# A change to a kernel

A Trainium2 kernel in Tile for eight cores. Each change is traced through the code before it is run; then its result is given, and at the end why.

## The inputs

From the reference program:

~~~python
kernel_name = 'mk_xattn_seq_d2_seqx_r4_8bc5f0'
~~~

The reference program's inputs, by name, type and shape, before any split over the cores:

~~~text
x: bfloat16 [16, 112, 256]
ctx_768: bfloat16 [16, 375, 192]
L0_xattn_ln1_g: bfloat16 [4, 256]
L0_xattn_ln1_b: bfloat16 [4, 256]
L0_xattn_w_qkv: bfloat16 [4, 256, 3072]
L0_xattn_w_sa_o: bfloat16 [4, 1024, 256]
L0_xattn_b_sa_o: bfloat16 [4, 256]
L0_xattn_ln2_g: bfloat16 [4, 256]
L0_xattn_ln2_b: bfloat16 [4, 256]
L0_xattn_w_q: bfloat16 [4, 256, 1024]
L0_xattn_w_kv: bfloat16 [4, 192, 2048]
L0_xattn_w_ca_o: bfloat16 [4, 1024, 256]
L0_xattn_b_ca_o: bfloat16 [4, 256]
L0_xattn_ln3_g: bfloat16 [4, 256]
L0_xattn_ln3_b: bfloat16 [4, 256]
L0_xattn_w_ff1: bfloat16 [4, 256, 1024]
L0_xattn_b_ff1: bfloat16 [4, 1024]
L0_xattn_w_ff2: bfloat16 [4, 1024, 256]
L0_xattn_b_ff2: bfloat16 [4, 256]
L1_xattn_W_proj: bfloat16 [192, 256]
L1_xattn_b_proj: bfloat16 [256]
L1_xattn_g_state: bfloat16 [256]
L1_xattn_beta_state: bfloat16 [256]
L1_xattn_g_input: bfloat16 [256]
L1_xattn_beta_input: bfloat16 [256]
L1_xattn_g_out: bfloat16 [256]
L1_xattn_beta_out: bfloat16 [256]
L1_xattn_W_u: bfloat16 [512, 256]
L1_xattn_b_u: bfloat16 [256]
L1_xattn_W_r: bfloat16 [512, 256]
L1_xattn_b_r: bfloat16 [256]
L1_xattn_W_n: bfloat16 [512, 256]
L1_xattn_b_n: bfloat16 [256]
~~~

## The kernel

This version passes the check below.

~~~python
import concourse.bass as bass
from concourse import mybir
from concourse.masks import make_identity
F = mybir.dt.float32
B = mybir.dt.bfloat16
AF = mybir.ActivationFunctionType
ALU = mybir.AluOpType
DEPTH, NB, N, S, D, CT, H, DH, MLP = 4, 2, 112, 375, 256, 192, 16, 64, 1024
INNER = H * DH
CH = 125
PADQ = 16
EPS = 1e-5
HP, LP = 60, -200
RLO, RHI = 1e-15, 1e15
def input_shard_spec():
    m = ("core_a", "core_b", "hbm")
    return {"x": (m, None, None), "ctx_768": (m, None, None)}
class Rot:
    def __init__(self, tiles):
        self.t, self.i = tiles, -1
    def next(self):
        self.i += 1
        return self.t[self.i % len(self.t)]
def kernel(tc, ins, outs):
    nc = tc.nc
    out = outs[0]
    L0 = lambda k: ins["L0_xattn_" + k]
    L1 = lambda k: ins["L1_xattn_" + k]
    kp = tc.sbuf_pool(name="keep", bufs=1)
    with kp as kp:
        K = {}
        with tc.sbuf_pool(name="const", bufs=1) as cp, tc.sbuf_pool(name="wp", bufs=1) as wp, \
                tc.sbuf_pool(name="wk", bufs=2) as wk, tc.psum_pool(name="ps", bufs=1) as pp:
            fast(tc, ins, L0, L1, K, kp, cp, wp, wk, pp)
        bad = nc.values_load(K["flag"][0:1, 0:1])
        with tc.If(bad != 0, preferred_fallthrough_block=False):
            with tc.sbuf_pool(name="sw", bufs=1) as wp, tc.sbuf_pool(name="sk", bufs=2) as wk, \
                    tc.psum_pool(name="sps", bufs=2) as pp:
                slow(tc, ins, L0, L1, K, wp, wk, pp)
        res, every = K["res"], K["every"]
        with tc.collective(replica_groups=[list(range(8))], shared_outs=[every[:]], sems=1) as cc:
            (recv,) = cc.sems
            cc.remote_dma_broadcast_einops(every[:], res[:].rearrange("p b d -> p (b d)"), remote_sem=recv, repeat="R p f -> S p R f")
            cc.wait_inc(recv, 16, acquire=[every[:]])
        nc.sync.dma_start(out=out.rearrange("(r b) n d -> n r b d", b=NB), in_=every[:].rearrange("p r (b d) -> p r b d", b=NB))
def fast(tc, ins, L0, L1, K, kp, cp, wp, wk, pp):
        nc = tc.nc
        def s_t():
            return pp.tile([128, 512], F, name="sc", tag="sc", bufs=3)
        def mm_t():
            return pp.tile([128, 512], F, name="ch", tag="ch", bufs=3)
        def f_t():
            return pp.tile([128, 512], F, name="fl", tag="fl", bufs=2)
        def o_t(shape, dt=F):
            return pp.tile(shape, dt, name="ch", tag="ch", bufs=3)
        ident = K["ident"] = kp.tile([128, 128], B, name="ident")
        make_identity(nc, ident[:])
        warm = kp.tile([1, 1], F, name="warm")
        nc.vector.memset(warm[:], 0.0)
        nc.scalar.activation(warm[:], warm[:], AF.Exp)
        mhalf = K["mhalf"] = kp.tile([128, 1], F, name="mhalf")
        nc.gpsimd.memset(mhalf[:], -0.5)
        xr0 = K["xr0"] = kp.tile([N, NB, D], B, name="xr0")
        cx = cp.tile([CH, NB, 3, CT], B, name="cx")
        nc.sync.dma_start(out=xr0[:], in_=ins["x"].rearrange("b n d -> n b d"))
        nc.sync.dma_start(out=cx[:, 0], in_=ins["ctx_768"][0].rearrange("(c p) d -> p c d", p=CH))
        lnp = [("ln1_g", 8), ("ln1_b", 8)]
        rest = [("ln2_g", 8), ("ln2_b", 8), ("ln3_g", 8), ("ln3_b", 8), ("b_ff1", 32), ("b_proj", 2), ("g_state", 2),
                ("beta_state", 2), ("g_input", 2), ("beta_input", 2), ("b_r", 2)]
        pidx = {}
        def load_rows(ks, name):
            n = sum(c for _, c in ks)
            prow = cp.tile([n, 128], B, name="prow" + name)
            pt = kp.tile([128, n], F, name="par" + name)
            r = 0
            for k, c in ks:
                src = L0(k).rearrange("l (k p) -> (l k) p", p=128) if c >= 8 else L1(k).rearrange("(k p) -> k p", p=128)
                nc.sync.dma_start(out=prow[r:r + c, :], in_=src)
                pidx[k] = (pt, r)
                r += c
            return prow, pt, n
        def turn_rows(prow, pt, n):
            tp = o_t([128, 128], B)
            nc.tensor.transpose(tp[:, 0:n], prow[:], ident[0:n, 0:n])
            nc.vector.tensor_copy(pt[:], tp[:, 0:n])
        def pcol(k, i, n=1):
            t, r = pidx[k]
            return t[:, r + i:r + i + n]
        K["pcol"] = pcol
        rowsA = load_rows(lnp, "a")
        KK = {"sa_o": 8, "q": 2, "ca_o": 8, "ff1": 2, "ff2": 8}
        W = {}
        def load_qkv(l):
            W["qkv", l] = w = wp.tile([128, 2, 3 * INNER], B, name="w_qkv", bufs=2)
            src = L0("w_qkv")[l].rearrange("(k p) n -> p k n", p=128)
            for j in range(3):
                nc.sync.dma_start(out=w[:, :, j * INNER:(j + 1) * INNER], in_=src[:, :, j * INNER:(j + 1) * INNER])
        def load_kv(l):
            W["kv", l] = wkv[l % 2]
            src = L0("w_kv")[l]
            nc.sync.dma_start(out=wkv[l % 2][:, 0, :], in_=src[0:128, :])
            nc.sync.dma_start(out=wkv[l % 2][0:64, 1, :], in_=src[128:192, :])
        def load_w(nm, l):
            w = L0("w_" + nm)[l]
            W[nm, l] = wp.tile([128, KK[nm], w.shape[1]], B, name="w_" + nm)
            nc.sync.dma_start(out=W[nm, l][:], in_=w.rearrange("(k p) n -> p k n", p=128))
        used = {}
        def after(nm, l):
            used[nm, l] = used.get((nm, l), 0) + 1
            if used[nm, l] == NB and l + 1 < DEPTH:
                load_w(nm, l + 1)
        wkv = [cp.tile([128, 2, 2 * INNER], B, name=f"wkv{i}") for i in range(2)]
        nc.vector.memset(wkv[0][64:128, 1, :], 0.0)
        for hf in range(2):
            cs = slice(hf * INNER, (hf + 1) * INNER)
            nc.sync.dma_start(out=wkv[0][:, 0, cs], in_=L0("w_kv")[0][0:128, cs])
            nc.sync.dma_start(out=wkv[0][0:64, 1, cs], in_=L0("w_kv")[0][128:192, cs])
            if hf == 0:
                load_qkv(0)
        W["kv", 0] = wkv[0]
        nc.sync.dma_start(out=cx[:, 1], in_=ins["ctx_768"][1].rearrange("(c p) d -> p c d", p=CH))
        bias3 = K["bias3"] = {}
        bias1 = K["bias1"] = {}
        def load_bias3(k):
            bias3[k] = kp.tile([N, DEPTH * D], B, name="bc_" + k)
            nc.sync.dma_start(out=bias3[k][:], in_=L0(k).rearrange("l d -> (l d)").partition_broadcast(N))
        load_w("sa_o", 0)
        load_bias3("b_sa_o")
        rowsB = load_rows(rest, "b")
        load_w("q", 0)
        load_w("ca_o", 0)
        load_bias3("b_ca_o")
        load_w("ff1", 0)
        load_w("ff2", 0)
        load_bias3("b_ff2")
        load_qkv(1)
        nc.vector.memset(wkv[1][64:128, 1, :], 0.0)
        load_kv(1)
        for k in ("g_out", "beta_out", "b_proj"):
            bias1[k] = kp.tile([128, D], B, name="bc1_" + k)
            nc.sync.dma_start(out=bias1[k][:], in_=L1(k)[:].partition_broadcast(128))
        turn_rows(*rowsA)
        xs = []
        for b in range(NB):
            x = wk.tile([N, D], F, name=f"x{b}", tag=f"x{b}", bufs=2)
            nc.vector.tensor_copy(x[:], xr0[:, b])
            xs.append(x)
        ctxT = K["ctxT"] = kp.tile([128, 2, 768], B, name="ctxT")
        nc.vector.memset(ctxT[64:128, 1, :], 0.0)
        for b in range(NB):
            nc.vector.memset(ctxT[:, :, b * 384 + S:(b + 1) * 384], 0.0)
        def ctx_T(b):
            for c in range(3):
                t0 = b * 384 + c * CH
                tp = o_t([128, 256], B)
                nc.tensor.transpose(tp[:, 0:CH], cx[:, b, c, 0:128], ident[0:CH, 0:CH])
                nc.tensor.transpose(tp[0:64, 128:128 + CH], cx[:, b, c, 128:192], ident[0:CH, 0:CH])
                nc.vector.tensor_copy(ctxT[:, 0, t0:t0 + CH], tp[:, 0:CH])
                nc.scalar.copy(ctxT[0:64, 1, t0:t0 + CH], tp[0:64, 128:128 + CH])
        def rot(n, shape, name, dt=B, pad=None, ones=None, eng=nc.gpsimd):
            ts = []
            for i in range(n):
                t = cp.tile(shape, dt, name=f"{name}{i}")
                if pad is not None:
                    eng.memset(t[(slice(None),) + pad], 0.0)
                if ones is not None:
                    nc.gpsimd.memset(t[(slice(None),) + ones], 1.0)
                ts.append(t)
            return Rot(ts)
        hTs = [rot(3, [128, 2 * N + PADQ], f"hT{b}", pad=(slice(2 * N, None),)) for b in range(NB)]
        aTs = [rot(2, [128, 8 * N + PADQ], f"aT{b}", pad=(slice(8 * N, None),)) for b in range(NB)]
        qbs = [Rot([cp.tile([128, 16 * N], B, name=f"qb{b}{i}") for i in range(2)]) for b in range(NB)]
        for b in range(NB):
            nc.vector.memset(qbs[b].t[0][:], 0.0)
            for i in range(8):
                nc.gpsimd.memset(qbs[b].t[1][:, i * 2 * N:(i + 1) * 2 * N], 0.0)
        ks_ = [rot(1, [128, 8 * N + PADQ], f"ks{b}", pad=(slice(8 * N, None),)) for b in range(NB)]
        vss = [rot(1, [N, H, DH + 1], f"vs{b}", ones=(slice(None), slice(DH, None))) for b in range(NB)]
        e1s = [rot(3, [N, 4 * N + PADQ], f"e1{b}", pad=(slice(4 * N, None),)) for b in range(NB)]
        e2s = [rot(3, [CH, 12 * N + PADQ], f"e2{b}", pad=(slice(12 * N, None),)) for b in range(NB)]
        kTs = [cp.tile([128, 8, 384], B, name=f"kT{b}") for b in range(NB)]
        vcs = [cp.tile([CH, 3, H, DH + 1], B, name=f"vc{b}") for b in range(NB)]
        ctx_T(0)
        for b in range(NB):
            nc.gpsimd.memset(kTs[b][:, :, S:384], 0.0)
            nc.gpsimd.memset(vcs[b][:, :, :, DH:DH + 1], 1.0)
        def ln_stats(x):
            st = wk.tile([N, 6], F, name="st", bufs=4)
            mv = wk.tile([N, 2], F, name="mv", bufs=4)
            rs = wk.tile([N, 1], F, name="rs", bufs=4)
            nc.vector.bn_stats(st[:], x)
            nc.vector.bn_aggr(mv[:], st[:])
            nc.vector.tensor_scalar_add(mv[:, 1:2], mv[:, 1:2], EPS)
            nc.gpsimd.tensor_tensor(rs[:], mv[:, 1:2], mhalf[0:N], op=ALU.pow)
            return mv, rs
        def ln_T(b, x, g, bt, l):
            with tc.high_priority(offset=HP):
                mv, rs = ln_stats(x[:])
                xn = wk.tile([N, D], B, name="xn", bufs=4)
                nc.vector.tensor_scalar(xn[:], x[:], mv[:, 0:1], rs[:], op0=ALU.subtract, op1=ALU.mult)
                return t_affine(b, xn, g, bt, l)
        def t_affine(b, xn, g, bt, l):
            hT = hTs[b].next()
            tp = o_t([128, 2, N], B)
            for k in range(2):
                nc.tensor.transpose(tp[:, k], xn[:, k * 128:(k + 1) * 128], ident[0:N, 0:N])
            for k in range(2):
                nc.vector.tensor_scalar(hT[:, k * N:(k + 1) * N], tp[:, k], pcol(g, 2 * l + k), pcol(bt, 2 * l + k),
                                        op0=ALU.mult, op1=ALU.add)
            return hT
        def ev(eng, o, i):
            if eng == "v":
                nc.vector.tensor_copy(o, i)
            else:
                nc.scalar.copy(o, i)
        def proj_T(w, hT, dst, engs, c0=0, bd=False):
            for g in range(2):
                ps = mm_t()
                for j in range(4):
                    m = g * 4 + j
                    for k in range(2):
                        nc.tensor.matmul(ps[:, j * N:(j + 1) * N], w[:, k, c0 + m * 128:c0 + (m + 1) * 128],
                                         hT[:, k * N:(k + 1) * N], start=k == 0, stop=k == 1)
                if bd:
                    d4 = dst[:, g * 8 * N:(g + 1) * 8 * N].rearrange("p (a i n) -> p a i n", i=2, n=N)
                    p3 = ps[:, 0:4 * N].rearrange("p (a n) -> p a n", n=N)
                    ev("v", d4[0:64, :, 0], p3[0:64])
                    ev("a", d4[64:128, :, 1], p3[64:128])
                else:
                    ev(engs[g % len(engs)], dst[:, g * 4 * N:(g + 1) * 4 * N], ps[:, 0:4 * N])
                yield 0.46
        def norm_group(O, attn, j, b, i):
            rc = rall[:, b, i * H + j * 4:i * H + j * 4 + 4]
            nc.vector.reciprocal(rc, O[0:N, :, DH])
            nc.vector.tensor_tensor(attn[:, j * 256:(j + 1) * 256].rearrange("p (h d) -> p h d", d=DH),
                                    O[0:N, :, 0:DH], rc.unsqueeze(2).to_broadcast([N, 4, DH]), op=ALU.mult)
        def attn_T(attn, aT, g, eng):
            tp = o_t([128, 4, N], B)
            for j in range(4):
                c = (g * 4 + j) * 128
                nc.tensor.transpose(tp[:, j], attn[:, c:c + 128], ident[0:N, 0:N])
            ev(eng, aT[:, g * 4 * N:(g + 1) * 4 * N].rearrange("p (a n) -> p a n", n=N), tp[:])
        def self_attn(b, q, kk, vs, aT, i):
            attn = wk.tile([N, INNER], B, name=f"attn{b}", bufs=2)
            for j in range(4):
                ps = s_t()
                e = e1s[b].next()
                for pl in range(2):
                    p = j * 2 + pl
                    nc.tensor.matmul(ps[:, pl * 2 * N:(pl + 1) * 2 * N], kk[:, p * N:p * N + 128],
                                     q[:, p * 2 * N:(p + 1) * 2 * N], start=True, stop=True)
                nc.scalar.activation(e[:, 0:4 * N], ps[0:N, 0:4 * N], AF.Exp, scale=0.125)
                O = o_t([128, 4, DH + 1])
                for hh in range(4):
                    nc.tensor.matmul(O[:, hh], e[:, hh * N:hh * N + 128], vs[:, j * 4 + hh], start=True, stop=True)
                norm_group(O, attn, j, b, i)
                yield 0.37
                if j % 2:
                    attn_T(attn, aT, j // 2, "a")
                    yield 0.23
        def cross_attn(b, q, kT, vc, aT, i):
            attn = wk.tile([N, INNER], B, name=f"attn{b}", bufs=2)
            for j in range(4):
                e = e2s[b].next()
                for u in range(3):
                    ps = s_t()
                    for v in range(2):
                        pl, c = (u * 2 + v) // 3, (u * 2 + v) % 3
                        p = j * 2 + pl
                        nc.tensor.matmul(ps[:, v * 2 * N:(v + 1) * 2 * N], kT[:, p, c * CH:c * CH + 128],
                                         q[:, p * 2 * N:(p + 1) * 2 * N], start=True, stop=True)
                    nc.scalar.activation(e[:, u * 4 * N:(u + 1) * 4 * N], ps[0:CH, 0:4 * N], AF.Exp, scale=0.125)
                    yield 0.23
                O = o_t([128, 4, DH + 1])
                for hh in range(4):
                    for c in range(3):
                        cc = (((hh // 2) * 3 + c) * 2 + hh % 2) * N
                        nc.tensor.matmul(O[:, hh], e[:, cc:cc + 128], vc[:, c, j * 4 + hh], start=c == 0, stop=c == 2)
                norm_group(O, attn, j, b, i)
                yield 0.4
                if j % 2:
                    attn_T(attn, aT, j // 2, "v")
                    yield 0.23
        def out_proj(aT, w, xb, b, xh=None):
            ps = mm_t()
            for k in range(8):
                nc.tensor.matmul(ps[:, 0:D], aT[:, k * N:k * N + 128], w[:, k], start=k == 0, stop=k == 7)
            if xh is not None:
                nc.vector.tensor_tensor(xh[:], ps[0:N, 0:D], xb[:], op=ALU.add)
            x = wk.tile([N, D], F, name=f"x{b}", tag=f"x{b}", bufs=2)
            nc.vector.tensor_tensor(x[:], ps[0:N, 0:D], xb[:], op=ALU.add)
            return x
        def add_bias(x, k, l):
            xb = wk.tile([N, D], F, name="xb", bufs=3)
            nc.gpsimd.tensor_tensor(xb[:], x[:], bias3[k][:, l * D:(l + 1) * D], op=ALU.add)
            return xb
        def kv_proj(l, b, w):
            kT, vc = kTs[b], vcs[b]
            for m in range(8):
                ps = f_t()
                for k in range(2):
                    nc.tensor.matmul(ps[:, 0:S], w[:, k, m * 128:(m + 1) * 128], ctxT[:, k, b * 384:b * 384 + S],
                                     start=k == 0, stop=k == 1)
                ev("a", kT[:, m, 0:S], ps[:, 0:S])
            for c in range(3):
                for hf in range(2):
                    ps = f_t()
                    for k in range(2):
                        t0 = b * 384 + c * CH
                        nc.tensor.matmul(ps[:], ctxT[:, k, t0:t0 + 128], w[:, k, INNER + hf * 512:INNER + (hf + 1) * 512],
                                         start=k == 0, stop=k == 1)
                    ev("v", vc[:, c, hf * 8:(hf + 1) * 8, 0:DH], ps[0:CH].rearrange("p (h d) -> p h d", d=DH))
        W1 = {}
        hb = cp.tile([128, 2], F, name="hb")
        def load_w1():
            for k in ("W_proj", "W_u", "W_r", "W_n"):
                kk = 2 if k == "W_proj" else 4
                W1[k] = cp.tile([128, kk, D], B, name="w1_" + k)
                if k == "W_proj":
                    nc.gpsimd.memset(W1[k][:], 0.0)
                    nc.sync.dma_start(out=W1[k][:, 0], in_=L1(k)[0:128])
                    nc.sync.dma_start(out=W1[k][0:64, 1], in_=L1(k)[128:192])
                else:
                    nc.sync.dma_start(out=W1[k][:], in_=L1(k).rearrange("(k p) n -> p k n", p=128))
            for i, k in enumerate(("b_u", "b_n")):
                nc.sync.dma_start(out=brow[0:1, i], in_=L1(k)[:].partition_broadcast(1))
            nc.vector.tensor_scalar_mul(hb[:], pcol("b_r", 0, 2), 0.5)
        def chain(b):
            x = xs[b]
            for l in range(DEPTH):
                if b == 0:
                    if 0 < l < DEPTH - 1:
                        load_qkv(l + 1)
                    if l == DEPTH - 2:
                        load_w1()
                w = W["qkv", l]
                hT = ln_T(b, x, "ln1_g", "ln1_b", l)
                xb = add_bias(x, "b_sa_o", l)
                if l == 0:
                    with tc.high_priority(offset=LP // 4):
                        kv_proj(l, b, W["kv", l])
                    if b:
                        load_kv(2)
                yield 0.11
                q, kb, vs = qbs[b].next(), ks_[b].next(), vss[b].next()
                yield from proj_T(w, hT, q, "", bd=True)
                yield from proj_T(w, hT, kb, "av", c0=INNER)
                for hf in range(2):
                    ps = mm_t()
                    for k in range(2):
                        nc.tensor.matmul(ps[:], hT[:, k * N:k * N + 128], w[:, k, 2 * INNER + hf * 512:2 * INNER + (hf + 1) * 512],
                                         start=k == 0, stop=k == 1)
                    ev("v", vs[:, hf * 8:(hf + 1) * 8, 0:DH], ps[0:N].rearrange("p (h d) -> p h d", d=DH))
                    yield 0.53
                aT = aTs[b].next()
                if l == 0 and b == 0:
                    ctx_T(1)
                    turn_rows(*rowsB)
                yield from self_attn(b, q, kb, vs, aT, 2 * l)
                x = out_proj(aT, W["sa_o", l], xb, b)
                after("sa_o", l)
                yield 1.05
                hT = ln_T(b, x, "ln2_g", "ln2_b", l)
                xb = add_bias(x, "b_ca_o", l)
                yield 0.11
                q = qbs[b].next()
                yield from proj_T(W["q", l], hT, q, "", bd=True)
                after("q", l)
                aT = aTs[b].next()
                yield from cross_attn(b, q, kTs[b], vcs[b], aT, 2 * l + 1)
                x = out_proj(aT, W["ca_o", l], xb, b)
                after("ca_o", l)
                yield 1.05
                if l + 1 == DEPTH:
                    with tc.high_priority(offset=LP):
                        tok_proj(b)
                if l + 1 < DEPTH:
                    with tc.high_priority(offset=LP):
                        kv_proj(l + 1, b, W["kv", l + 1])
                    if b == NB - 1 and l + 3 < DEPTH:
                        load_kv(l + 3)
                hT = ln_T(b, x, "ln3_g", "ln3_b", l)
                xb = add_bias(x, "b_ff2", l)
                yield 0.11
                gT = aTs[b].next()
                for g in range(2):
                    ps = mm_t()
                    for j in range(4):
                        m = g * 4 + j
                        for k in range(2):
                            nc.tensor.matmul(ps[:, j * N:(j + 1) * N], W["ff1", l][:, k, m * 128:(m + 1) * 128],
                                             hT[:, k * N:(k + 1) * N], start=k == 0, stop=k == 1)
                    for j in range(4):
                        m = g * 4 + j
                        nc.scalar.activation(gT[:, m * N:(m + 1) * N], ps[:, j * N:(j + 1) * N], AF.Gelu,
                                             bias=pcol("b_ff1", l * 8 + m))
                after("ff1", l)
                yield 0.94
                xh = wk.tile([N, D], B, name="xh") if l == DEPTH - 1 else None
                x = out_proj(gT, W["ff2", l], xb, b, xh)
                after("ff2", l)
                yield 1.05
            yield from final(b, x, xh)
        res = K["res"] = kp.tile([N, NB, D], B, name="res")
        K["every"] = kp.tile([N, 8, NB * D], B, name="every")
        NR = DEPTH * 2 * H + 1
        rall = cp.tile([N, NB, NR], F, name="rall")
        ones = cp.tile([N, 1], B, name="ones")
        nc.vector.memset(ones[:], 1.0)
        tok = [cp.tile([CH, 3, D + 1], B, name=f"tok{b}") for b in range(NB)]
        tokT = [cp.tile([128, 2, 384], B, name=f"tokT{b}") for b in range(NB)]
        orow = cp.tile([128, 128], B, name="orow")
        brow = cp.tile([128, 2, D], B, name="brow")
        def tok_proj(b):
            for m in range(2):
                ps = f_t()
                for k in range(2):
                    nc.tensor.matmul(ps[:, 0:S], W1["W_proj"][:, k, m * 128:(m + 1) * 128], ctxT[:, k, b * 384:b * 384 + S],
                                     start=k == 0, stop=k == 1)
                nc.vector.tensor_scalar_add(tokT[b][:, m, 0:S], ps[:, 0:S], pcol("b_proj", m))
            for c in range(3):
                ps = f_t()
                t0 = b * 384 + c * CH
                for k in range(2):
                    nc.tensor.matmul(ps[:, 0:D], ctxT[:, k, t0:t0 + 128], W1["W_proj"][:, k, :], start=k == 0, stop=k == 1)
                nc.vector.tensor_tensor(tok[b][:, c, 0:D], ps[0:CH, 0:D], bias1["b_proj"][0:CH], op=ALU.add)
        def final(b, x, xh):
            tp = o_t([128, 2, N], B)
            for k in range(2):
                nc.tensor.transpose(tp[:, k], xh[:, k * 128:(k + 1) * 128], ident[0:N, 0:N])
            xT = wk.tile([128, 2, N], B, name="xT")
            nc.vector.tensor_copy(xT[:], tp[:])
            ps = s_t()
            for c in range(3):
                for k in range(2):
                    nc.tensor.matmul(ps[:, c * N:(c + 1) * N], tokT[b][:, k, c * CH:c * CH + 128], xT[:, k],
                                     start=k == 0, stop=k == 1)
            e = e2s[b].next()
            nc.scalar.activation(e[:, 0:3 * N], ps[0:CH, 0:3 * N], AF.Exp, scale=1.0 / 16.0)
            O = o_t([128, D + 1])
            for c in range(3):
                nc.tensor.matmul(O[:], e[:, c * N:c * N + 128], tok[b][:, c], start=c == 0, stop=c == 2)
            psT = ln_T(b, x, "g_state", "beta_state", 0)
            psh = wk.tile([128, 2 * N], B, name="psh")
            nc.gpsimd.tensor_scalar(psh[:], psT[:, 0:2 * N], 0.5, None, op0=ALU.mult)
            pr, pu, pn = (f_t(), s_t()), f_t(), s_t()
            st = wk.tile([N, 6], F, name="st", bufs=4)
            mv = wk.tile([N, 2], F, name="mv", bufs=4)
            rs = wk.tile([N, 1], F, name="rs", bufs=4)
            ee = wk.tile([N, 1], F, name="ee")
            xn = wk.tile([N, D], B, name="xn", bufs=4)
            rc = rall[:, b, NR - 1:NR]
            with tc.high_priority(offset=HP):
                nc.vector.tensor_copy(rc, O[0:N, D:D + 1])
                nc.vector.bn_stats(st[:], O[0:N, 0:D])
                nc.gpsimd.tensor_scalar(ee[:], rc, rc, EPS, op0=ALU.mult, op1=ALU.mult)
                nc.vector.bn_aggr(mv[:], st[:])
                nc.vector.tensor_tensor(mv[:, 1:2], mv[:, 1:2], ee[:], op=ALU.add)
                nc.gpsimd.tensor_tensor(rs[:], mv[:, 1:2], mhalf[0:N], op=ALU.pow)
                nc.vector.tensor_scalar(xn[:], O[0:N, 0:D], mv[:, 0:1], rs[:], op0=ALU.subtract, op1=ALU.mult)
            for m in range(2):
                for k in range(2):
                    nc.tensor.matmul(pr[m][:, 0:N], W1["W_r"][:, k, m * 128:(m + 1) * 128],
                                     psT[:, k * N:(k + 1) * N], start=k == 0, stop=False)
            nc.tensor.matmul(pu[:, 0:D], orow[:], brow[:, 0], start=True, stop=False)
            for k in range(2):
                nc.tensor.matmul(pu[:, 0:D], psT[:, k * N:k * N + 128], W1["W_u"][:, k], start=False, stop=False)
            nc.tensor.matmul(pn[:, 0:D], orow[:], brow[:, 1], start=True, stop=False)
            inT = t_affine(b, xn, "g_input", "beta_input", 0)
            for m in range(2):
                for k in range(2):
                    nc.tensor.matmul(pr[m][:, 0:N], W1["W_r"][:, 2 + k, m * 128:(m + 1) * 128],
                                     inT[:, k * N:(k + 1) * N], start=False, stop=k == 1)
            for k in range(2):
                nc.tensor.matmul(pu[:, 0:D], inT[:, k * N:k * N + 128], W1["W_u"][:, 2 + k], start=False, stop=k == 1)
            for k in range(2):
                nc.tensor.matmul(pn[:, 0:D], inT[:, k * N:k * N + 128], W1["W_n"][:, 2 + k], start=False, stop=False)
            rr = wk.tile([128, 2 * N], F, name="rr")
            rp = hTs[b].next()
            for m in range(2):
                ms = slice(m * N, (m + 1) * N)
                nc.scalar.activation(rr[:, ms], pr[m][:, 0:N], AF.Tanh, bias=hb[:, m:m + 1], scale=0.5)
                nc.vector.scalar_tensor_tensor(rp[:, ms], rr[:, ms], 1.0, psh[:, ms], op0=ALU.add, op1=ALU.mult)
            for k in range(2):
                nc.tensor.matmul(pn[:, 0:D], rp[:, k * N:k * N + 128], W1["W_n"][:, k], start=False, stop=k == 1)
            zu = wk.tile([N, D], F, name="zu")
            nc.scalar.activation(zu[:], pu[0:N, 0:D], AF.Tanh, scale=0.5)
            nc.vector.tensor_scalar(zu[:], zu[:], 0.5, 0.5, op0=ALU.mult, op1=ALU.add)
            ax = wk.tile([N, D], F, name="ax")
            nc.vector.tensor_tensor(ax[:], zu[:], x[:], op=ALU.mult)
            nc.vector.tensor_tensor(ax[:], x[:], ax[:], op=ALU.subtract)
            zn = wk.tile([N, D], F, name="zn")
            with tc.high_priority(offset=HP):
                nc.scalar.activation(zn[:], pn[0:N, 0:D], AF.Tanh)
                nc.vector.tensor_tensor(zn[:], zu[:], zn[:], op=ALU.mult)
                nc.vector.tensor_tensor(zn[:], zn[:], ax[:], op=ALU.add)
                mv, rs = ln_stats(zn[:])
                nc.vector.scalar_tensor_tensor(zn[:], zn[:], mv[:, 0:1], bias1["g_out"][0:N], op0=ALU.subtract, op1=ALU.mult)
                nc.vector.scalar_tensor_tensor(res[:, b], zn[:], rs[:], bias1["beta_out"][0:N], op0=ALU.mult, op1=ALU.add)
            yield 1.0
        nc.gpsimd.memset(orow[:], 0.0)
        nc.gpsimd.memset(orow[0:1], 1.0)
        nc.gpsimd.memset(brow[:], 0.0)
        for b in range(NB):
            nc.gpsimd.memset(tokT[b][:, :, S:384], 0.0)
            nc.gpsimd.memset(tok[b][:, :, D:D + 1], 1.0)
        gens = [chain(b) for b in range(NB)]
        vt = [0.0, 7.0]
        live = [0, 1]
        while live:
            b = min(live, key=lambda i: vt[i])
            try:
                vt[b] += next(gens[b])
            except StopIteration:
                live.remove(b)
        ok = wk.tile([N, NB * NR], F, name="ok")
        rf = rall[:].rearrange("p b r -> p (b r)")
        nc.vector.scalar_tensor_tensor(ok[:], rf, RLO, rf, op0=ALU.max, op1=ALU.is_equal)
        nc.vector.scalar_tensor_tensor(ok[:], rf, RHI, ok[:], op0=ALU.is_le, op1=ALU.mult)
        okr = wk.tile([N, 1], B, name="okr")
        nc.vector.tensor_reduce(okr[:], ok[:], axis=mybir.AxisListType.X, op=ALU.min)
        pf = o_t([128, 8])
        nc.tensor.matmul(pf[0:1, 0:1], okr[:], ones[:], start=True, stop=True)
        flag = K["flag"] = kp.tile([1, 1], mybir.dt.int32, name="flag")
        nc.vector.tensor_scalar(flag[:], pf[0:1, 0:1], N - 0.5, None, op0=ALU.is_lt)
def slow(tc, ins, L0, L1, K, wp, wk, pp):
    nc = tc.nc
    ident, pcol, ctxT, bias3, bias1 = (K[k] for k in ("ident", "pcol", "ctxT", "bias3", "bias1"))
    AX = mybir.AxisListType.X
    def ps():
        return pp.tile([128, 512], F, name="pm", tag="pm")
    def transp(dst, src, n, m):
        t = pp.tile([128, 128], B, name="pt", tag="pt")
        nc.tensor.transpose(t[0:m, 0:n], src, ident[0:n, 0:n])
        nc.vector.tensor_copy(dst, t[0:m, 0:n])
    def load(w, kk, name):
        t = wp.tile([128, kk, w.shape[1]], B, name=name)
        if w.shape[0] % 128:
            nc.vector.memset(t[64:128, kk - 1, :], 0.0)
            for k in range(kk):
                r = min(128, w.shape[0] - k * 128)
                nc.sync.dma_start(out=t[0:r, k], in_=w[k * 128:k * 128 + r])
        else:
            nc.sync.dma_start(out=t[:], in_=w.rearrange("(k p) n -> p k n", p=128))
        return t
    def ln(x, dst):
        st = wk.tile([N, 6], F, name="st")
        mv = wk.tile([N, 2], F, name="mv")
        rs = wk.tile([N, 1], F, name="rs")
        nc.vector.bn_stats(st[:], x)
        nc.vector.bn_aggr(mv[:], st[:])
        nc.vector.tensor_scalar_add(mv[:, 1:2], mv[:, 1:2], EPS)
        nc.gpsimd.tensor_tensor(rs[:], mv[:, 1:2], K["mhalf"][0:N], op=ALU.pow)
        nc.vector.tensor_scalar(dst, x, mv[:, 0:1], rs[:], op0=ALU.subtract, op1=ALU.mult)
    def ln_T(x, g, bt, l, name):
        xn = wk.tile([N, D], B, name="xn")
        ln(x, xn[:])
        hT = wk.tile([128, 2, N], B, name=name)
        for k in range(2):
            transp(hT[:, k], xn[:, k * 128:(k + 1) * 128], N, 128)
            nc.vector.tensor_scalar(hT[:, k], hT[:, k], pcol(g, 2 * l + k), pcol(bt, 2 * l + k), op0=ALU.mult, op1=ALU.add)
        return hT
    def mm(dst, lhs, rhs, kk):
        for k in range(kk):
            nc.tensor.matmul(dst, lhs(k), rhs(k), start=k == 0, stop=k == kk - 1)
    def soft(s, nk, scale, vfun, dst, nd):
        mx = wk.tile([N, 1], F, name="mx")
        sm = wk.tile([N, 1], F, name="sm")
        e = wk.tile([N, 384], B, name="e")
        nc.vector.tensor_reduce(mx[:], s, axis=AX, op=ALU.max)
        nc.vector.tensor_scalar_mul(mx[:], mx[:], -scale)
        nc.scalar.activation(e[:, 0:nk], s, AF.Exp, bias=mx[:], scale=scale, accum_out=sm[:])
        nc.vector.reciprocal(sm[:], sm[:])
        ch = CH if nk == S else nk
        eT = wk.tile([128, 3, N], B, name="eT")
        O = ps()
        for c in range(nk // ch):
            transp(eT[0:ch, c], e[:, c * ch:(c + 1) * ch], N, ch)
        mm(O[0:N, 0:nd], lambda c: eT[0:ch, c], vfun, nk // ch)
        nc.vector.tensor_scalar_mul(dst, O[0:N, 0:nd], sm[:])
    def attn_out(qT, kT, nk, v, w, x, bias):
        a = wk.tile([N, INNER], B, name="a")
        for h in range(H):
            o, p = (h % 2) * 64, h // 2
            s = ps()
            nc.tensor.matmul(s[0:N, 0:nk], qT[o:o + 64, p], kT[o:o + 64, p, 0:nk], start=True, stop=True)
            soft(s[0:N, 0:nk], nk, 0.125, lambda c: v[:, c, h * DH:(h + 1) * DH], a[:, h * DH:(h + 1) * DH], DH)
        aT = wk.tile([128, 8, N], B, name="aT")
        for k in range(8):
            transp(aT[:, k], a[:, k * 128:(k + 1) * 128], N, 128)
        return resid(aT, w, x, bias)
    def resid(aT, w, x, bias):
        o = ps()
        mm(o[0:N, 0:D], lambda k: aT[:, k], lambda k: w[:, k], 8)
        y = wk.tile([N, D], F, name="x", bufs=3)
        nc.vector.tensor_tensor(y[:], o[0:N, 0:D], x[:], op=ALU.add)
        nc.vector.tensor_tensor(y[:], y[:], bias, op=ALU.add)
        return y
    def proj_T(w, hT, c0, name):
        t = wk.tile([128, 8, N], B, name=name)
        for m in range(8):
            o = ps()
            mm(o[:, 0:N], lambda k: w[:, k, c0 + m * 128:c0 + (m + 1) * 128], lambda k: hT[:, k], 2)
            nc.vector.tensor_copy(t[:, m], o[:, 0:N])
        return t
    xs = []
    for b in range(NB):
        x = wk.tile([N, D], F, name="x", bufs=3)
        nc.vector.tensor_copy(x[:], K["xr0"][:, b])
        xs.append(x)
    for l in range(DEPTH):
        bl = lambda k: bias3[k][:, l * D:(l + 1) * D]
        wqkv = load(L0("w_qkv")[l], 2, "wqkv")
        wkv = load(L0("w_kv")[l], 2, "wkv")
        wl = {k: load(L0("w_" + k)[l], kk, "w" + k) for k, kk in (("sa_o", 8), ("q", 2), ("ca_o", 8), ("ff1", 2), ("ff2", 8))}
        for b in range(NB):
            x, t0 = xs[b], b * 384
            hT = ln_T(x[:], "ln1_g", "ln1_b", l, "hT")
            qT = proj_T(wqkv, hT, 0, "qT")
            kT = proj_T(wqkv, hT, INNER, "kT")
            v = wk.tile([N, 1, INNER], B, name="v")
            for hf in range(2):
                o = ps()
                c0 = 2 * INNER + hf * 512
                mm(o[0:N], lambda k: hT[:, k], lambda k: wqkv[:, k, c0:c0 + 512], 2)
                nc.vector.tensor_copy(v[:, 0, hf * 512:(hf + 1) * 512], o[0:N])
            x = attn_out(qT, kT, N, v, wl["sa_o"], x, bl("b_sa_o"))
            hT = ln_T(x[:], "ln2_g", "ln2_b", l, "hT")
            qT = proj_T(wl["q"], hT, 0, "qT")
            kc = wk.tile([128, 8, S], B, name="kc", bufs=1)
            vc = wk.tile([CH, 3, INNER], B, name="vc", bufs=1)
            for m in range(8):
                o = ps()
                mm(o[:, 0:S], lambda k: wkv[:, k, m * 128:(m + 1) * 128], lambda k: ctxT[:, k, t0:t0 + S], 2)
                nc.vector.tensor_copy(kc[:, m], o[:, 0:S])
            for c in range(3):
                for hf in range(2):
                    o = ps()
                    c0 = INNER + hf * 512
                    mm(o[0:CH], lambda k: ctxT[:, k, t0 + c * CH:t0 + (c + 1) * CH], lambda k: wkv[:, k, c0:c0 + 512], 2)
                    nc.vector.tensor_copy(vc[:, c, hf * 512:(hf + 1) * 512], o[0:CH])
            x = attn_out(qT, kc, S, vc, wl["ca_o"], x, bl("b_ca_o"))
            hT = ln_T(x[:], "ln3_g", "ln3_b", l, "hT")
            gT = wk.tile([128, 8, N], B, name="gT")
            for m in range(8):
                o = ps()
                mm(o[:, 0:N], lambda k: wl["ff1"][:, k, m * 128:(m + 1) * 128], lambda k: hT[:, k], 2)
                nc.scalar.activation(gT[:, m], o[:, 0:N], AF.Gelu, bias=pcol("b_ff1", l * 8 + m))
            xs[b] = resid(gT, wl["ff2"], x, bl("b_ff2"))
    for k in ("b_u", "b_n"):
        bias1[k] = wp.tile([128, D], B, name="s_" + k)
        nc.sync.dma_start(out=bias1[k][:], in_=L1(k)[:].partition_broadcast(128))
    w1 = {k: load(L1(k), kk, "w1" + k) for k, kk in (("W_proj", 2), ("W_u", 4), ("W_r", 4), ("W_n", 4))}
    for b in range(NB):
        x, t0 = xs[b], b * 384
        tokT = wk.tile([128, 2, S], B, name="tokT")
        tok = wk.tile([CH, 3, D], B, name="tok")
        for m in range(2):
            o = ps()
            mm(o[:, 0:S], lambda k: w1["W_proj"][:, k, m * 128:(m + 1) * 128], lambda k: ctxT[:, k, t0:t0 + S], 2)
            nc.vector.tensor_scalar_add(tokT[:, m], o[:, 0:S], pcol("b_proj", m))
        for c in range(3):
            o = ps()
            mm(o[0:CH, 0:D], lambda k: ctxT[:, k, t0 + c * CH:t0 + (c + 1) * CH], lambda k: w1["W_proj"][:, k], 2)
            nc.vector.tensor_tensor(tok[:, c], o[0:CH, 0:D], bias1["b_proj"][0:CH], op=ALU.add)
        xh = wk.tile([N, D], B, name="xh")
        nc.vector.tensor_copy(xh[:], x[:])
        xT = wk.tile([128, 2, N], B, name="xT")
        for k in range(2):
            transp(xT[:, k], xh[:, k * 128:(k + 1) * 128], N, 128)
        s = ps()
        mm(s[0:N, 0:S], lambda k: xT[:, k], lambda k: tokT[:, k], 2)
        rt = wk.tile([N, D], F, name="rt")
        soft(s[0:N, 0:S], S, 1.0 / 16.0, lambda c: tok[:, c], rt[:], D)
        psT = ln_T(x[:], "g_state", "beta_state", 0, "psT")
        inT = ln_T(rt[:], "g_input", "beta_input", 0, "inT")
        cat = lambda k: (psT if k < 2 else inT)[:, k % 2]
        rp = wk.tile([128, 2, N], B, name="rp")
        hb = wk.tile([128, 2], F, name="hb")
        nc.vector.tensor_scalar_mul(hb[:], pcol("b_r", 0, 2), 0.5)
        for m in range(2):
            o = ps()
            mm(o[:, 0:N], lambda k: w1["W_r"][:, k, m * 128:(m + 1) * 128], cat, 4)
            r = wk.tile([128, N], F, name="r")
            nc.scalar.activation(r[:], o[:, 0:N], AF.Tanh, bias=hb[:, m:m + 1], scale=0.5)
            nc.vector.tensor_scalar(r[:], r[:], 0.5, 0.5, op0=ALU.mult, op1=ALU.add)
            nc.vector.tensor_tensor(rp[:, m], r[:], psT[:, m], op=ALU.mult)
        u = wk.tile([N, D], F, name="u")
        o = ps()
        mm(o[0:N, 0:D], cat, lambda k: w1["W_u"][:, k], 4)
        nc.vector.tensor_tensor(u[:], o[0:N, 0:D], bias1["b_u"][0:N], op=ALU.add)
        nc.scalar.activation(u[:], u[:], AF.Tanh, scale=0.5)
        z = wk.tile([N, D], F, name="z")
        o = ps()
        mm(o[0:N, 0:D], lambda k: (rp if k < 2 else inT)[:, k % 2], lambda k: w1["W_n"][:, k], 4)
        nc.vector.tensor_tensor(z[:], o[0:N, 0:D], bias1["b_n"][0:N], op=ALU.add)
        nc.scalar.activation(z[:], z[:], AF.Tanh)
        nc.vector.tensor_tensor(z[:], z[:], x[:], op=ALU.subtract)
        nc.vector.scalar_tensor_tensor(z[:], u[:], 1.0, z[:], op0=ALU.add, op1=ALU.mult)
        nc.vector.scalar_tensor_tensor(z[:], z[:], 0.5, x[:], op0=ALU.mult, op1=ALU.add)
        ln(z[:], z[:])
        nc.vector.tensor_tensor(z[:], z[:], bias1["g_out"][0:N], op=ALU.mult)
        nc.vector.tensor_tensor(K["res"][:, b], z[:], bias1["beta_out"][0:N], op=ALU.add)
~~~

## The check

Each version is built for the chip and then run in the instruction-level simulator with its race detector on. The run must end, and the outputs must be finite and agree with the reference within bounds. A version can fail by a data race, a semaphore race, a deadlock, NaN or inf, wrong values, a read of memory that it has not written, or a refusal by the build. The simulator fills memory that was never written with NaN and refuses most reads of bytes that still belong to an earlier tile. Tile gives a tile its slot at its first write; tiles of one tag take their slots in the order in which the code first writes them, while other ready work may be reordered; a deadlock over slots is found when the kernel is built.

## Change 1, to the kernel above

~~~diff
--- before.py
+++ after.py
@@ -505,7 +505,7 @@
             nc.gpsimd.memset(tokT[b][:, :, S:384], 0.0)
             nc.gpsimd.memset(tok[b][:, :, D:D + 1], 1.0)
         gens = [chain(b) for b in range(NB)]
-        vt = [0.0, 7.0]
+        vt = [0.0, 12.0]
         live = [0, 1]
         while live:
             b = min(live, key=lambda i: vt[i])
~~~

### Trace

1. The diff has one hunk. `vt = [0.0, 7.0]` becomes `[0.0, 12.0]`. It touches no shape, address, tag or semaphore directly. It changes the order in which `min(live, key=...)` interleaves `chain(0)` and `chain(1)`, hence the traced order of shared weight loads (`w_qkv`, `w_sa_o`, `w_q`, `w_ca_o`, `w_ff1`, `w_ff2`, `wkv`), shared tags (`xb`, `st`, `ch`, `sc`, `fl`) and `W[...]` lookups.

2. Segment start times within a layer, from the yields: ln1 at 0; q projection at 0.11 and 0.57; k at 1.03 and 1.49; v at 1.95 and 2.48; self attention from 3.01 (four of 0.37, two of 0.23 = 1.94); `sa_o` at 4.95; ln2 at 6.00; q at 6.11; `after("q")` at 7.03; cross attention takes 4×(0.69+0.40)+0.46 = 4.82; `ca_o` at 11.85; next kv and ln3 at 12.90; ff1 at 13.01; ff2 at 13.95; end at 15.00. So chain 1 trails by 12 of a 15-unit layer.

3. Can chain 0 look up a weight that `after` has not loaded yet? The load needs `used[nm, l] == NB`, so chain 1 must pass first. For `sa_o`, chain 1 finishes layer 0 at 12+4.95 = 16.95, and chain 0 asks for layer 1 at 19.95. For `q`: 19.03 against 21.11. For `ca_o`: 23.85 against 26.85. For ff1: 25.01 against 28.01. For ff2: 25.95 against 28.95. The gap repeats each layer, as both clocks move by 15; the last, layer 2 to 3, has the same margins. The smallest margin is 2.08, on `q`. No KeyError and no missing weight.

4. `w_qkv` has two slots. Chain 0 calls `load_qkv(2)` at 15.00, reusing the slot of layer 0. Has chain 1 read layer 0 by then? Its reads start at 12.11 and the last, v half 1, is traced at 14.48. At 30.00, `load_qkv(3)` replaces layer 1; chain 1's last read of it is at 29.48. The readers precede the load, and the slot's release depends on them, none of which needs the new tile. Close, at 0.52, but closed.

5. `wkv` tiles are persistent, so traced order decides contents. `load_kv(2)` writes `wkv[0]` at 12.00, right after `kv_proj(0, 1, ...)`; chain 0's read was at 0. Chain 0 reads `W["kv", 1]` = `wkv[1]` at 12.90, chain 1 at 24.90, and `load_kv(3)` follows in that same segment. `kv_proj(2, 0)` comes at 27.90, after the load at 12.00; `kv_proj(3, 0)` at 42.90, after 24.90. Each version is read by both chains before being overwritten. Negative priority leaves the tracked dependencies in force.

6. Is context or parameter data ready? `ctx_T(1)` and `turn_rows(*rowsB)` run in chain 0 at 3.01; chain 1 starts at 12.00, and chain 0 first uses rowsB at 6.00. `load_w1` is issued at 30.00, and the first `tok_proj` is at 57.90. Both close.

7. Shared `xb`, three slots. Live spans per chain are 0–4.95, 6.00–11.85 and 12.90–13.95, one at a time, so at most two are live together. Under strict rotation, the chain 1 tile opened at 12.00 lives to 16.95 while chain 0 opens two, at 12.90 and 15.00; the third opens later, at 18.00. No slot cycle.

8. PSUM tags: does any tile stay open across a yield? `proj_T`, `self_attn`, `cross_attn`, `out_proj` and the ff1 groups all evacuate before yielding, and `final` yields only at its end. In `final`, `pr`, `pu`, `pn` use two `fl` and two `sc` slots; their readers need `ch` tiles and W1, not a further `fl`. Chain 1's `tok_proj` at 69.90 is traced after chain 0's `final` at 60.00, so it merely queues.

9. `x0`/`x1`, `attn0`/`attn1`, `hTs`, `aTs`, `qbs`, `e1s`, `e2s`, `kTs` and `vcs` are per chain, so a different lag changes no rotation within them. `st`, `mv`, `rs` and `xn` are consumed within their segment. `rall` is read after the `while live` loop, when both chains have ended.

10. Arithmetic and operands of each chain are the same. The riskiest access is the `W["q", 1]` lookup, closed by 19.03 < 21.11. The forecast is a pass, with more idle time at the ends as the likely effect.

Verdict before the run: it passes the check (chance of passing: 93 in 100).

### Result

The version passed the check.

## Why change 1 passed

A near version read memory that it had not written, or went out of bounds:

~~~text
concourse.bass_interp.WorkerFailure: Worker process crashed during simulation: 1 (exit code 1), 2 (exit code 1), 3 (exit code 1), 4 (exit code 1), 5 (exit code 1), 6 (exit code 1), 7 (exit code 1), 8 (exit code 1)
Worker 1 raised RuntimeError: Attempt to read data for sbuf tensor ctxT_188 (id: 32) accessed memory that's uninitialized
(The other workers' errors are in this exception's `raised`, and on stderr.)
~~~

From that version to this one:

~~~diff
--- before.py
+++ after.py
@@ -506,5 +506,5 @@
             nc.gpsimd.memset(tok[b][:, :, D:D + 1], 1.0)
         gens = [chain(b) for b in range(NB)]
-        vt = [0.0, 2.0]
+        vt = [0.0, 12.0]
         live = [0, 1]
         while live:
~~~

The easiest place to break is the first read of the second context's columns. `chain(1)` at layer 0 calls `kv_proj(l, b, W["kv", l])` in its first segment. That reads `ctxT[:, k, b * 384:b * 384 + S]`, which `ctx_T(1)` fills from inside `chain(0)`, under `if l == 0 and b == 0`.

Chain 0 reaches that call at clock 0.11 + 4×0.46 + 2×0.53 = 3.01. With `vt = [0.0, 12.0]`, chain 1 starts at 12.00, so the writes are traced first and Tile orders the reads behind them.

In the near version, `vt = [0.0, 2.0]` lets chain 1 in once chain 0's clock stands at 2.48. Its `kv_proj` is traced before any `ctx_T(1)`. The memsets cover only the padding columns and partitions 64 to 127 of the second block, so the rest of the second context's columns is unwritten. This matches the message's "sbuf tensor ctxT_188 ... accessed memory that's uninitialized"; the message does not name the instruction, but in the code `kv_proj(0, 1, ...)` is the only read of these columns traced before `ctx_T(1)`.

The deciding rule comes from the code and the message: dependencies follow traced order, and a later write cannot supply an earlier read. The larger lag also has an upper side. Chain 1 reaches `after("q", 0)` at 19.03, before chain 0 looks up `W["q", 1]` at 21.11.

On a chip. No chip run of this version is shown, and a pass in the simulator leaves that open.

The trace in hindsight. The forecast was right. Step 6 decides the case against the near version: `ctx_T(1)` at 3.01 precedes chain 1's start at 12.00. Steps 3 and 5 close what a longer lag endangers. Recounted margins are 2.08 for `q`, 0.52 for the `w_qkv` slot at both reuses (14.48 against 15.00, 29.48 against 30.00), and 15.90 between `load_kv(2)` at 12.00 and the first `kv_proj` that reads it, at 27.90; the `kv_proj` at 12.90 reads `wkv[1]`, which that load does not touch. The pass settles the open doubts about `xb` and PSUM slots in steps 7 and 8 for the build and simulator only. Step 10's remark on idle time is not run.

To carry over. When a change moves the start offset between interleaved chains, recompute the clock at which each shared buffer is written in one chain and first read in the other, and check late reads against slot reuse as well.
